# Four-layer graph attention network over a batch of 128-node graphs

A Trainium2 kernel in raw Bass, and a series of changes to it. Each change is traced through the code, then its result is given.

Each engine runs its own program, and semaphores counted per graph order them. Setup splits `w1`, `w2` and `w_proj` into `hi` and `lo` parts for float32r matmuls and appends attention columns to them. `run_turns` then pipelines the graphs: a turn handles graph `step - skew` for skews 0 to 6 (SP loads at skew -1), with six prologue turns, a `Fori` loop unrolled six times, and tail turns. PE writes scores, transposes and products into `bank_a`, `bank_b`, `bank_c` and `bank_e`; Activation normalises, exponentiates and copies; DVE computes statistics, softmax arithmetic and residuals; Pool makes scales, masks and shifted scores; SP loads and stores. `after` waits for a count from `made`, which is the graph's index plus one, less `back`, and skips counts of zero or below.

## The inputs

The reference program's inputs, by name, type and shape:

~~~text
x: float32 [128, 128, 512]
adj: int32 [128, 128, 128]
L0_gnn_W: float32 [512, 512]
L0_gnn_a1: float32 [512, 1]
L0_gnn_a2: float32 [512, 1]
L1_gnn_W1: float32 [512, 1024]
L1_gnn_att_src1: float32 [4, 256]
L1_gnn_att_dst1: float32 [4, 256]
L1_gnn_b1: float32 [1024]
L1_gnn_W2: float32 [1024, 512]
L1_gnn_att_src2: float32 [1, 512]
L1_gnn_att_dst2: float32 [1, 512]
L1_gnn_b2: float32 [512]
L2_gnn_attn_w_src: float32 [512]
L2_gnn_attn_w_dst: float32 [512]
L2_gnn_attn_b: float32 [1]
L3_gnn_W_proj: float32 [512, 512]
L3_gnn_W_att: float32 [8, 128]
L3_gnn_b_att: float32 [8]
~~~

## The kernel

This version passes the check below.

~~~python
from contextlib import ExitStack
import concourse.bass as bass
from concourse import mybir
ALU = mybir.AluOpType
ACT = mybir.ActivationFunctionType
AX_X = mybir.AxisListType.X
F32 = mybir.dt.float32
F32R = mybir.dt.float32r
BF16 = mybir.dt.bfloat16
I32 = mybir.dt.int32
P = 128
SKEW = 6
UNROLL = 6
SLOPE = 0.2
BIG = 5.0e9
EPS = 1e-5
class Graph:
    def __init__(self, turn, skew):
        self.turn, self.skew = turn, skew
        self.offset = turn.step - skew
    @property
    def live(self):
        return self.turn.loop is not None or 0 <= self.offset < self.turn.graphs
    def slot(self, ring):
        return self.offset % ring
    def made(self, back=0):
        return self.turn.value(UNROLL, self.offset + 1 - back)
    def turns_of(self, ring, each, back=0):
        return self.turn.value(UNROLL // ring * each, ((self.offset - back) // ring + 1) * each)
    def index(self):
        return self.turn.value(UNROLL, self.offset)
class Turn:
    def __init__(self, eng, graphs, step, loop=None, kept=None):
        self.eng, self.graphs, self.step, self.loop, self.kept = eng, graphs, step, loop, kept
    def graph(self, skew):
        return Graph(self, skew)
    def value(self, scale, add):
        if self.loop is None:
            return add
        if (scale, add) not in self.kept:
            self.kept[scale, add] = self.eng.snap(self.loop * scale + add)
        return self.kept[scale, add]
def after(eng, sem, value):
    if isinstance(value, int) and value <= 0:
        return
    eng.wait_ge(sem, value)
def after_apart(eng, sem, value, passed):
    after(eng, sem, value)
    if not isinstance(value, int):
        eng.sem_inc(passed, 1)
def run_turns(eng, graphs, turn_body, before=0):
    turns = graphs + SKEW
    loops = (graphs - SKEW) // UNROLL
    for n in range(SKEW):
        turn_body(Turn(eng, graphs, n))
    if loops > 1:
        with eng.Fori(0, loops) as loop:
            kept = {}
            for j in range(UNROLL):
                turn_body(Turn(eng, graphs, SKEW + j, loop, kept))
    else:
        loops = 0
    for n in range(SKEW + loops * UNROLL, turns):
        turn_body(Turn(eng, graphs, n))
def build(nc, x, adj, a0_w, a0_a1, a0_a2, w1, att_src1, att_dst1, b1, w2, att_src2, att_dst2, b2,
          attn_src, attn_dst, attn_b, w_proj, w_att, b_att, ident_in, out):
    G, N, D = x.shape
    H1, F1 = att_src1.shape
    D1 = H1 * F1
    H3 = w_att.shape[0]
    K3 = w_att.shape[1] // 2
    assert N == P and D == 512 and D1 % P == 0 and H3 * K3 == D
    C = D // P
    C1 = D1 // P
    E1 = D1 + 2 * H1
    B1 = E1 // 3
    E2 = D + 4
    B2 = E2 // 2
    B3 = D // 2 + H3
    HB = H3 // 2
    KA = K3 + 1
    NMIN = 96
    assert E1 % 6 == 0 and B1 <= 512
    with ExitStack() as ctx:
        def sb(name, shape, dt=F32):
            return ctx.enter_context(nc.sbuf_tensor(name, shape, dt))
        def psum(name, shape):
            return ctx.enter_context(nc.psum_tensor(name, shape, F32))
        sems = {}
        def sem(name):
            if name not in sems:
                sems[name] = ctx.enter_context(nc.semaphore(name))
            return sems[name]
        ident = sb("ident", [P, P])
        nident = sb("nident", [P, P])
        identb = sb("identb", [P, P], BF16)
        offdiag = sb("offdiag", [P, P], BF16)
        nhalf = sb("nhalf", [P, 1])
        w1_hi = sb("w1_hi", [P, C, E1], F32R)
        w1_lo = sb("w1_lo", [P, C, E1], F32R)
        w2_hi = sb("w2_hi", [P, C1, E2], F32R)
        w2_lo = sb("w2_lo", [P, C1, E2], F32R)
        w3_hi = sb("w3_hi", [P, C, 2 * B3], F32R)
        w3_lo = sb("w3_lo", [P, C, 2 * B3], F32R)
        b1_row = sb("b1_row", [P, E1])
        b2_row = sb("b2_row", [P, E2])
        s_row = {0: sb("s_row0", [P, D]), 2: sb("s_row2", [P, D])}
        t_row = {0: sb("t_row0", [P, D]), 2: sb("t_row2", [P, D])}
        attn_b_all = sb("attn_b_all", [P, 1])
        b_att_all = sb("b_att_all", [P, H3])
        XR, MR, X1R, X3R, OR = 3, 6, 3, 2, 2
        x_in = sb("x_in", [P, XR, D])
        adj_in = sb("adj_in", [P, XR, P], I32)
        mask = sb("mask", [P, MR, P], BF16)
        mask_loop = sb("mask_loop", [P, MR, P], BF16)
        x1 = sb("x1", [P, X1R, D])
        x2 = sb("x2", [P, D])
        x3 = sb("x3", [P, X3R, D])
        out_sb = sb("out_sb", [P, OR, D])
        h = [sb(f"h{i}", [P, D]) for i in range(4)]
        bn = [sb(f"bn{i}", [P, 6]) for i in range(4)]
        mv = [sb(f"mv{i}", [P, 2]) for i in range(4)]
        rs = [sb(f"rs{i}", [P, 3]) for i in range(4)]
        st = {i: sb(f"st{i}", [P, 2]) for i in (0, 2)}
        product = sb("product", [P, 2, D])
        one = ("L0", "L1b", "L2")
        nl1 = {k: sb(f"nl_{k}", [P, 2, P]) for k in one}
        nm1 = {k: sb(f"nm_{k}", [P, 1]) for k in one}
        p1 = {k: sb(f"p_{k}", [P, P]) for k in one}
        pT1 = {k: sb(f"pT_{k}", [P, P]) for k in one}
        sum1 = {k: sb(f"sum_{k}", [P, 2]) for k in one}
        hT_hi = {k: sb(f"hT_hi{k}", [P, D], F32R) for k in (1, 3)}
        hT_lo = {k: sb(f"hT_lo{k}", [P, D], F32R) for k in (1, 3)}
        xl = sb("xl", [P, E1])
        nlB = sb("nlB", [P, 2, H1, P])
        nmB = sb("nmB", [P, H1])
        dB = sb("dB", [P, H1, P])
        pB = sb("pB", [P, H1, P])
        sumB = sb("sumB", [P, 2, H1])
        pTB = sb("pTB", [P, H1, P])
        elu = sb("elu", [P, C1, P])
        g1 = sb("g1", [P, C1, P])
        g_hi = sb("g_hi", [P, C1, P], F32R)
        g_lo = sb("g_lo", [P, C1, P], F32R)
        xl2 = sb("xl2", [P, E2])
        xa = sb("xa", [P, H3 * KA + NMIN - KA])
        st3 = sb("st3", [P, 2, H3])
        nlE = sb("nlE", [P, H3, P])
        nmE = sb("nmE", [P, H3])
        pE = sb("pE", [P, H3, P])
        pTE = sb("pTE", [P, H3, P])
        rcE = sb("rcE", [P, 2, HB])
        rE = sb("rE", [P, D])
        bank_a = psum("bank_a", [P, 512])
        bank_b = psum("bank_b", [P, 3, 512])
        bank_c = psum("bank_c", [P, 2, 512])
        bank_e = psum("bank_e", [P, 2, 512])
        xa_heads = xa[:, 0:H3 * KA].rearrange("p (h k) -> p h k", h=H3)
        stage = [nlB[:].rearrange("p a h n -> p (a h n)"), elu[:].rearrange("p c n -> p (c n)")]
        att1 = [pE[:].rearrange("p h n -> p (h n)"), pTE[:].rearrange("p h n -> p (h n)")]
        att2 = [x_in[:, 0, :], x_in[:, 1, :]]
        att3 = [x1[:, 0, :], x1[:, 1, :]]
        multiplied = nlE[:].rearrange("p h n -> p (h n)")
        ext = sb("ext", [P, 2, 16])
        w_chunks = [("w1", c) for c in range(C)] + [("w2", c) for c in range(C1)] + [("w3", c) for c in range(C)]
        a0_stage = x3
        block = ctx.enter_context(nc.Block())
        def w_parts(kind):
            if kind == "w1":
                return w1_hi, w1_lo, [(0, 0, D1)], (D1, D1 + H1), H1, att1
            if kind == "w2":
                return w2_hi, w2_lo, [(0, 0, D)], (D, D + 1), 1, att2
            return w3_hi, w3_lo, [(0, 0, D // 2), (B3, D // 2, D // 2)], (D // 2, D // 2 + B3), H3, att3
        w_dram = {"w1": w1.rearrange("(c p) n -> c p n", p=P), "w2": w2.rearrange("(c p) n -> c p n", p=P),
                  "w3": w_proj.rearrange("(c p) n -> c p n", p=P)}
        w_cols = {"w1": D1, "w2": D, "w3": D}
        @block.sync
        def _(sp):
            consts_in, w_in = sem("consts_in"), [sem("w_in0"), sem("w_in1")]
            def row(src):
                return src.rearrange("(a n) -> a n", a=1)
            sp.dma_start(ident[:], ident_in).then_inc(consts_in, 16)
            for dst, src in (
                (att1[1][:, 0:D1], row(att_src1.rearrange("h f -> (h f)"))),
                (att1[0][:, 0:D1], row(att_dst1.rearrange("h f -> (h f)"))),
                (att2[1], att_src2), (att2[0], att_dst2),
                (b1_row[:, 0:D1], row(b1)), (b2_row[:, 0:D], row(b2)),
                (s_row[2][:], row(attn_src)), (t_row[2][:], row(attn_dst)),
                (attn_b_all[:], row(attn_b)), (b_att_all[:], row(b_att)),
            ):
                sp.dma_start(dst, src.to_broadcast([P, src.shape[1]])).then_inc(consts_in, 16)
            for i in range(2):
                src = w_att[:, i * K3:(i + 1) * K3].rearrange("(a h) k -> a h k", a=1)
                sp.dma_start(att3[i].rearrange("p (h k) -> p h k", h=H3),
                             src.to_broadcast([P, H3, K3])).then_inc(consts_in, 16)
            sp.dma_start(st3[:, 0, 0:C], a0_a1.rearrange("(p c) a -> p (c a)", p=P)).then_inc(consts_in, 16)
            sp.dma_start(st3[:, 1, 0:C], a0_a2.rearrange("(p c) a -> p (c a)", p=P)).then_inc(consts_in, 16)
            for c in range(C):
                dst = (x3[:, c, :] if c < 2 else out_sb[:, c - 2, :])
                sp.dma_start(dst, a0_w.rearrange("(p c) f -> c p f", p=P)[c]).then_inc(consts_in, 16)
            for n, (kind, c) in enumerate(w_chunks):
                after(sp, sem("w_split"), n - 1)
                sp.dma_start(stage[n % 2][:, 0:w_cols[kind]], w_dram[kind][c]).then_inc(w_in[n % 2], 16)
            after(sp, sem("w_split"), len(w_chunks))
            def load(g):
                s = g.slot(XR)
                after(sp, sem("x1_made"), g.made(XR))
                after(sp, sem("mask_made"), g.made(XR))
                sp.dma_start(x_in[:, s, :], x[g.index()]).then_inc(sem(f"x_loaded{s}"), 16)
                sp.dma_start(adj_in[:, s, :], adj[g.index()]).then_inc(sem(f"x_loaded{s}"), 16)
            def store(g):
                s = g.slot(OR)
                after(sp, sem("out_made"), g.made())
                sp.dma_start(out[g.index()], out_sb[:, s, :]).then_inc(sem(f"out_stored{s}"), 16)
            ahead = Turn(sp, G, 0).graph(0)
            load(ahead)
            def turn(t):
                g = t.graph(-1)
                if t.loop is not None or g.live:
                    load(g)
                if t.graph(6).live:
                    store(t.graph(6))
            run_turns(sp, G, turn)
            for s in range(OR):
                after(sp, sem(f"out_stored{s}"), 16 * len(range(s, G, OR)))
        @block.tensor
        def _(pe):
            mm = nc.tensor.matmul
            after(pe, sem("consts_in"), 16 * CONSTS)
            for i in range(2):
                for c in range(C):
                    w = x3[:, c, :] if c < 2 else out_sb[:, c - 2, :]
                    last = mm(bank_e[:, i, :], st3[:, i, c:c + 1].to_broadcast([P, P]), w,
                              start=(c == 0), stop=(c == C - 1))
            last.then_inc(sem("u0_made"), 1)
            after(pe, sem("setup_done"), 3)
            def masks_and_t(bank, mask_l, mask_r, t_cols):
                heads = len(t_cols)
                mm(bank[:, 0:heads * P], mask_l, mask_r, start=True, stop=False)
                for k, t_col in enumerate(t_cols):
                    last = mm(bank[:, k * P:(k + 1) * P], t_col.to_broadcast([P, P]), nident[:],
                              start=False, stop=(k == heads - 1))
                return last
            def direct(m, heads):
                if heads == 1:
                    return identb[:], m
                return identb[:], m.rearrange("p (a n) -> p a n", a=1).to_broadcast([P, heads, P])
            def turned(m, heads):
                if heads == 1:
                    return m, identb[:]
                return m, identb[:].rearrange("p (a n) -> p a n", a=1).to_broadcast([P, heads, P])
            def to_columns(bank, src):
                for c in range(C):
                    last = nc.tensor.transpose(bank[:, c * P:(c + 1) * P], src[:, c * P:(c + 1) * P], ident[:])
                return last
            def project(banks, width, chunks, total, hi, lo, w_hi, w_lo):
                for c in chunks:
                    for n, (a, w) in enumerate(((hi, w_hi), (hi, w_lo), (lo, w_hi))):
                        for b in range(len(banks)):
                            last = mm(banks[b][:, 0:width], a(c), w[:, c, b * width:(b + 1) * width],
                                      start=(c == 0 and n == 0), stop=(c == total - 1 and n == 2))
                return last
            def turn(t):
                A, B, Cg, Dg, E, Z = [t.graph(k) for k in (1, 2, 3, 4, 5, 6)]
                if Z.live:
                    for i in range(2):
                        after(pe, sem(f"L3_exp{i}"), Z.made())
                        for k in range(HB):
                            head = i * HB + k
                            last = nc.tensor.transpose(bank_e[:, i, k * P:(k + 1) * P], pE[:, head, :], ident[:])
                        last.then_inc(sem(f"L3_turned{i}"), 1)
                if A.live:
                    after(pe, sem("st_made0"), A.made())
                    after(pe, sem("masks_made"), A.made())
                    if t.loop is None:
                        after(pe, sem("x1_made"), A.made(1))
                    after(pe, sem("x3_made"), A.made(4))
                    m_l, m_r = direct(mask[:, A.slot(MR), :], 1)
                    masks_and_t([bank_a][0], m_l, m_r, [st[0][:, 1:2]]).then_inc(sem("L0_scores"), 1)
                if Z.live:
                    for i in range(2):
                        after(pe, sem(f"L3_pT{i}"), Z.made())
                        for k in range(HB):
                            head = i * HB + k
                            last = mm(bank_e[:, i, k * KA:k * KA + NMIN], pTE[:, head, :],
                                      xa[:, head * KA:head * KA + NMIN], start=True, stop=True)
                    last.then_inc(sem("L3_out"), 1)
                if B.live:
                    after(pe, sem("h_made1"), B.made())
                    after(pe, sem("L1a_pT"), B.made(1))
                    to_columns(bank_b[:, 2, :], h[1][:]).then_inc(sem("L1a_hT"), 1)
                if A.live:
                    after(pe, sem("L0_exp"), A.made())
                    nc.tensor.transpose(bank_a[:, 0:P], p1["L0"][:], ident[:]).then_inc(sem("L0_turned"), 1)
                if Cg.live:
                    if t.loop is None and t.step == 3:
                        after(pe, sem("w_split"), C + C1)
                    after(pe, sem("g_lo_first"), Cg.made())
                    after(pe, sem("x2_made"), Cg.made(1))
                    project([bank_c[:, 0, :], bank_c[:, 1, :]], B2, range(C1 // 2), C1,
                            lambda c: g_hi[:, c, :], lambda c: g_lo[:, c, :], w2_hi, w2_lo)
                if B.live:
                    if t.loop is None and t.step == 2:
                        after(pe, sem("w_split"), C)
                    after(pe, sem("L1a_hT_lo"), B.made())
                    after(pe, sem("g_made_last"), B.made(1))
                    project([bank_b[:, b, :] for b in range(3)], B1, range(C), C,
                            lambda c: hT_hi[1][:, c * P:(c + 1) * P], lambda c: hT_lo[1][:, c * P:(c + 1) * P],
                            w1_hi, w1_lo).then_inc(sem("L1a_xl"), 1)
                if A.live:
                    after(pe, sem("L0_pT"), A.made())
                    mm(bank_a[:], pT1["L0"][:], h[0][:], start=True, stop=True).then_inc(sem("L0_out"), 1)
                if E.live:
                    after(pe, sem("h_made3"), E.made())
                    after(pe, sem("out_read"), E.made(1))
                    to_columns(bank_e[:, 0, :], h[3][:]).then_inc(sem("L3_hT"), 1)
                if B.live:
                    after(pe, sem("xl_made"), B.made())
                    m_l, m_r = turned(mask_loop[:, B.slot(MR), :], H1)
                    masks_and_t(bank_b[:, 2, :], m_l, m_r,
                                [xl[:, D1 + H1 + k:D1 + H1 + k + 1] for k in range(H1)]).then_inc(sem("L1a_scores"), 1)
                if Dg.live:
                    after(pe, sem("st_made2"), Dg.made())
                    if A.live:
                        after(pe, sem("x1_made"), A.made())
                    else:
                        after(pe, sem("x3_made"), Dg.made(1))
                    m_l, m_r = direct(mask_loop[:, Dg.slot(MR), :], 1)
                    masks_and_t(bank_a, m_l, m_r, [st[2][:, 1:2]]).then_inc(sem("L2_scores"), 1)
                if Cg.live:
                    after(pe, sem("g_lo_last"), Cg.made())
                    project([bank_c[:, 0, :], bank_c[:, 1, :]], B2, range(C1 // 2, C1), C1,
                            lambda c: g_hi[:, c, :], lambda c: g_lo[:, c, :], w2_hi, w2_lo).then_inc(sem("L1b_xl"), 1)
                if E.live:
                    if t.loop is None and t.step == 5:
                        after(pe, sem("w_split"), len(w_chunks))
                    after(pe, sem("L3_hT_lo"), E.made())
                    project([bank_e[:, 0, :], bank_e[:, 1, :]], B3, range(C), C,
                            lambda c: hT_hi[3][:, c * P:(c + 1) * P], lambda c: hT_lo[3][:, c * P:(c + 1) * P],
                            w3_hi, w3_lo).then_inc(sem("L3_xl"), 1)
                if Dg.live:
                    after(pe, sem("L2_exp"), Dg.made())
                    nc.tensor.transpose(bank_a[:, 0:P], p1["L2"][:], ident[:]).then_inc(sem("L2_turned"), 1)
                if Cg.live:
                    after(pe, sem("xl2_made"), Cg.made())
                    m_l, m_r = turned(mask_loop[:, Cg.slot(MR), :], 1)
                    masks_and_t(bank_c[:, 0, :], m_l, m_r, [xl2[:, D + 1:D + 2]]).then_inc(sem("L1b_scores"), 1)
                if Dg.live:
                    after(pe, sem("L2_pT"), Dg.made())
                    mm(bank_a[:], pT1["L2"][:], h[2][:], start=True, stop=True).then_inc(sem("L2_out"), 1)
                def scores3(i):
                    if E.live:
                        after(pe, sem("xa_made"), E.made())
                        m_l, m_r = direct(mask[:, E.slot(MR), :], HB)
                        masks_and_t(bank_e[:, i, :], m_l, m_r,
                                    [st3[:, 1, i * HB + k:i * HB + k + 1] for k in range(HB)])\
                            .then_inc(sem(f"L3_scores{i}"), 1)
                scores3(0)
                if B.live:
                    after(pe, sem("L1a_prob"), B.made())
                    for k in range(H1):
                        last = nc.tensor.transpose(bank_b[:, 2, k * P:(k + 1) * P], pB[:, k, :], ident[:])
                    last.then_inc(sem("L1a_turned"), 1)
                scores3(1)
                if Cg.live:
                    after(pe, sem("L1b_exp"), Cg.made())
                    nc.tensor.transpose(bank_c[:, 0, 0:P], p1["L1b"][:], ident[:]).then_inc(sem("L1b_turned"), 1)
                if B.live:
                    after(pe, sem("L1a_pT"), B.made())
                    for c in range(C1):
                        bank, at = c // (C1 // 2), c % (C1 // 2)
                        last = mm(bank_b[:, bank, at * P:(at + 1) * P], xl[:, c * P:(c + 1) * P],
                                  pTB[:, c * P // F1, :], start=(at == 0), stop=(at == C1 // 2 - 1))
                        if at == C1 // 2 - 1:
                            last.then_inc(sem(f"L1a_out{bank}"), 1)
                if Cg.live:
                    after(pe, sem("L1b_pT"), Cg.made())
                    mm(bank_c[:, 1, :], pT1["L1b"][:], xl2[:, 0:D], start=True, stop=True)\
                        .then_inc(sem("L1b_out"), 1)
            run_turns(pe, G, turn)
        @block.scalar
        def _(act):
            activation = nc.scalar.activation
            for n, (kind, c) in enumerate(w_chunks):
                hi, lo, cols, (s_at, t_at), heads, att = w_parts(kind)
                after(act, sem("w_in0" if n % 2 == 0 else "w_in1"), 16 * (n // 2 + 1))
                for to, frm, count in cols:
                    activation(hi[:, c, to:to + count], stage[n % 2][:, frm:frm + count], ACT.Copy)\
                        .then_inc(sem("w_hi"), 1)
                after(act, sem("ext_made"), n + 1)
                activation(hi[:, c, s_at:s_at + heads], ext[:, n % 2, 0:heads], ACT.Copy).then_inc(sem("w_hi"), 1)
                activation(hi[:, c, t_at:t_at + heads], ext[:, n % 2, 8:8 + heads], ACT.Copy).then_inc(sem("w_hi"), 1)
                if kind == "w2":
                    activation(hi[:, c, D + 2:E2], ext[:, n % 2, 8:10], ACT.Copy, scale=0.0).then_inc(sem("w_hi"), 1)
            def norm(layer, g, free):
                src = {0: x_in[:, g.slot(XR), :], 1: x1[:, g.slot(X1R), :], 2: x2[:], 3: x3[:, g.slot(X3R), :]}[layer]
                after(act, sem(f"rs_made{layer}"), g.made())
                after(act, sem(free[0]), g.made(free[1]))
                activation(h[layer][:], src, ACT.Relu, bias=rs[layer][:, 2:3], scale=rs[layer][:, 1:2])\
                    .then_inc(sem(f"h_made{layer}"), 1)
            def exp_one(key, g):
                after(act, sem(f"{key}_min"), g.made())
                after(act, sem(f"{key}_turned"), g.made(1))
                after(act, sem(f"{key}_recip"), g.made(1))
                activation(p1[key][:], nl1[key][:, 1, :], ACT.Exp, bias=nm1[key][:], scale=-1.0,
                           accum_out=sum1[key][:, 0:1]).then_inc(sem(f"{key}_exp"), 1)
            def pT_one(key, g, bank):
                after(act, sem(f"{key}_turned"), g.made())
                after(act, sem(f"{key}_out"), g.made(1))
                activation(pT1[key][:], bank, ACT.Copy).then_inc(sem(f"{key}_pT"), 1)
            def turn(t):
                N0, A, B, Cg, Dg, E, Z = [t.graph(k) for k in range(7)]
                if Z.live:
                    for i in range(2):
                        after(act, sem(f"L3_turned{i}"), Z.made())
                        after(act, sem("L3_out"), Z.made(1))
                        activation(pTE[:, i * HB:(i + 1) * HB, :],
                                   bank_e[:, i, :].rearrange("p (k n) -> p k n", k=HB), ACT.Copy)\
                            .then_inc(sem(f"L3_pT{i}"), 1)
                if Dg.live:
                    norm(2, Dg, ("L2_out", 1))
                if A.live:
                    exp_one("L0", A)
                if B.live:
                    after(act, sem("L1a_hT"), B.made())
                    after(act, sem("L1a_xl"), B.made(1))
                    activation(hT_hi[1][:], bank_b[:, 2, :], ACT.Copy).then_inc(sem("L1a_hT_hi"), 1)
                if A.live:
                    pT_one("L0", A, bank_a[:, 0:P])
                if E.live:
                    after(act, sem("L3_hT"), E.made())
                    after(act, sem("L3_xl"), E.made(1))
                    activation(hT_hi[3][:], bank_e[:, 0, :], ACT.Copy).then_inc(sem("L3_hT_hi"), 1)
                if N0.live:
                    norm(0, N0, ("L0_out", 1))
                if A.live:
                    norm(1, A, ("L1a_hT", 1))
                if Dg.live:
                    exp_one("L2", Dg)
                    pT_one("L2", Dg, bank_a[:, 0:P])
                if B.live:
                    after(act, sem("L1a_shifted"), B.made())
                    after(act, sem("L1a_prob"), B.made(1))
                    activation(dB[:], dB[:], ACT.Exp, scale=-1.0).then_inc(sem("L1a_exp"), 1)
                if E.live:
                    after(act, sem("st3_made"), E.made())
                    after(act, sem("L3_out"), E.made(1))
                    src = bank_e[:, :, 0:D // 2].rearrange("p b (k n) -> p b k n", k=HB)
                    activation(xa_heads[:, :, 0:K3].rearrange("p (b k) n -> p b k n", b=2), src, ACT.Copy)\
                        .then_inc(sem("xa_made"), 1)
                if Cg.live:
                    exp_one("L1b", Cg)
                if B.live:
                    after(act, sem("L1a_turned"), B.made())
                    after(act, sem("L1a_out1"), B.made(1))
                    activation(pTB[:], bank_b[:, 2, :].rearrange("p (k n) -> p k n", k=H1), ACT.Copy)\
                        .then_inc(sem("L1a_pT"), 1)
                if Cg.live:
                    pT_one("L1b", Cg, bank_c[:, 0, 0:P])
                if Dg.live:
                    norm(3, Dg, ("L3_hT", 1))
                def elu_exp(i):
                    if B.live:
                        after(act, sem(f"L1a_out{i}"), B.made())
                        after(act, sem(("g_made_first", "g_made_last")[i]), B.made(1))
                        half = slice(i * (C1 // 2), (i + 1) * (C1 // 2))
                        activation(elu[:, half, :], bank_b[:, i, :].rearrange("p (c n) -> p c n", c=C1 // 2),
                                   ACT.Exp).then_inc(sem(f"elu_exp{i}"), 1)
                def g_high(i):
                    if B.live:
                        after(act, sem(("g_made_first", "g_made_last")[i]), B.made())
                        after(act, sem("L1b_xl"), B.made(1))
                        half = slice(i * (C1 // 2), (i + 1) * (C1 // 2))
                        activation(g_hi[:, half, :], g1[:, half, :], ACT.Copy).then_inc(sem(f"g_hi{i}"), 1)
                def exp3(i):
                    if E.live:
                        after(act, sem(f"L3_shifted{i}"), E.made())
                        after(act, sem(f"L3_turned{i}"), E.made(1))
                        activation(pE[:, i * HB:(i + 1) * HB, :], nlE[:, i * HB:(i + 1) * HB, :], ACT.Exp,
                                   scale=-1.0).then_inc(sem(f"L3_exp{i}"), 1)
                elu_exp(0)
                elu_exp(1)
                g_high(0)
                exp3(0)
                g_high(1)
                exp3(1)
            run_turns(act, G, turn)
        @block.vector
        def _(dve):
            tt, ts, stt = nc.vector.tensor_tensor, nc.vector.tensor_scalar, nc.vector.scalar_tensor_tensor
            after(dve, sem("consts_in"), 16 * CONSTS)
            ts(nident[:], ident[:], -1.0, None, ALU.mult).then_inc(sem("setup_done"), 1)
            nc.vector.tensor_copy(identb[:], ident[:]).then_inc(sem("setup_done"), 1)
            ts(offdiag[:], ident[:], -1.0, 1.0, ALU.mult, ALU.add).then_inc(sem("setup_vec"), 1)
            nc.vector.memset(nhalf[:], -0.5).then_inc(sem("setup_vec"), 1)
            ts(att1[0][:, 0:D1], att1[0][:, 0:D1], -1.0, None, ALU.mult).then_inc(sem("setup_vec"), 1)
            ts(att2[0], att2[0], -1.0, None, ALU.mult).then_inc(sem("setup_vec"), 1)
            ts(att3[0], att3[0], -1.0, None, ALU.mult).then_inc(sem("setup_vec"), 1)
            ts(s_row[2][:], s_row[2][:], -1.0, None, ALU.mult).then_inc(sem("setup_vec"), 1)
            nc.vector.memset(b1_row[:, D1:E1], 0.0).then_inc(sem("setup_vec"), 1)
            nc.vector.memset(b2_row[:, D:E2], 0.0).then_inc(sem("setup_vec"), 1)
            nc.vector.memset(xa[:], 1.0).then_inc(sem("setup_done"), 1)
            after(dve, sem("u0_made"), 1)
            ts(s_row[0][:], bank_e[:, 0, :], -1.0, None, ALU.mult).then_inc(sem("setup_vec"), 1)
            nc.vector.tensor_copy(t_row[0][:], bank_e[:, 1, :]).then_inc(sem("setup_vec"), 1)
            dve.wait_ge(sem("setup_vec"), 10)
            his = 0
            for n, (kind, c) in enumerate(w_chunks):
                hi, lo, cols, (s_at, t_at), heads, att = w_parts(kind)
                width = w_cols[kind]
                after(dve, sem("w_in0" if n % 2 == 0 else "w_in1"), 16 * (n // 2 + 1))
                after(dve, sem("w_split"), n)
                for i in range(2):
                    if i or n:
                        after(dve, sem("ext_sums"), 2 * n + i)
                    tt(multiplied[:, 0:width], stage[n % 2][:, 0:width], att[i][:, 0:width], ALU.mult)\
                        .then_inc(sem("ext_products"), 1)
                    after(dve, sem("ext_products"), 2 * n + i + 1)
                    last = nc.vector.tensor_reduce(
                        ext[:, n % 2, 8 * i:8 * i + heads],
                        multiplied[:, 0:width].rearrange("p (h k) -> p h k", h=heads), AX_X, ALU.add)
                    last.then_inc(sem("ext_sums"), 1)
                after(dve, sem("ext_sums"), 2 * n + 2)
                nc.vector.tensor_copy(ext[:, n % 2, 8 + heads:10], ext[:, n % 2, 0:2 - heads])\
                    .then_inc(sem("ext_made"), 1) if heads < 2 else \
                    nc.vector.memset(nm1["L0"][:], 0.0).then_inc(sem("ext_made"), 1)
                his += len(cols) + 2 + (kind == "w2")
                after(dve, sem("w_hi"), his)
                after(dve, sem("ext_made"), n + 1)
                parts = [(to, stage[n % 2][:, frm:frm + count], count) for to, frm, count in cols]
                parts += [(s_at, ext[:, n % 2, 0:heads], heads), (t_at, ext[:, n % 2, 8:8 + heads], heads)]
                if kind == "w2":
                    parts.append((D + 2, hi[:, c, D + 2:E2].bitcast(F32), 2))
                for k, (to, whole, count) in enumerate(parts):
                    last = tt(lo[:, c, to:to + count], whole, hi[:, c, to:to + count].bitcast(F32), ALU.subtract)
                last.then_inc(sem("w_split"), 1)
            after(dve, sem("w_split"), len(w_chunks))
            def stats(layer, g, src):
                nc.vector.bn_stats(bn[layer][:], src).then_inc(sem(f"bn_made{layer}"), 1)
                after(dve, sem(f"bn_made{layer}"), g.made())
                after_apart(dve, sem(f"rs_made{layer}"), g.made(1), sem("passed_dve"))
                nc.vector.bn_aggr(mv[layer][:], bn[layer][:]).then_inc(sem(f"mv_made{layer}"), 1)
            def score_columns(layer, g, scores):
                after(dve, sem(f"h_made{layer}"), g.made())
                after(dve, sem(scores), g.made(1))
                for i, (row, sign) in enumerate(((s_row, 1.0), (t_row, 1.0))):
                    last = nc.vector.tensor_tensor_reduce(product[:, i, :], h[layer][:], row[layer][:], sign, 0.0,
                                                          ALU.mult, ALU.add, st[layer][:, i:i + 1])
                last.then_inc(sem(f"st_made{layer}"), 1)
            def softmax_one(key, g, bank, ns, bias=None):
                after(dve, sem(f"{key}_scores"), g.made())
                after(dve, sem(f"{key}_exp"), g.made(1))
                if bias is None:
                    ts(nl1[key][:, 0, :], bank, ns, None, ALU.add).then_inc(sem(f"{key}_v"), 1)
                else:
                    ts(nl1[key][:, 0, :], bank, ns, bias, ALU.add, ALU.subtract).then_inc(sem(f"{key}_v"), 1)
                after(dve, sem(f"{key}_v"), g.made())
                stt(nl1[key][:, 1, :], nl1[key][:, 0, :], SLOPE, nl1[key][:, 0, :], ALU.mult, ALU.min)\
                    .then_inc(sem(f"{key}_nl"), 1)
                after(dve, sem(f"{key}_nl"), g.made())
                nc.vector.tensor_reduce(nm1[key][:], nl1[key][:, 1, :], AX_X, ALU.min).then_inc(sem(f"{key}_min"), 1)
            def recip_one(key, g):
                after(dve, sem(f"{key}_exp"), g.made())
                nc.vector.reciprocal(sum1[key][:, 1:2], sum1[key][:, 0:1]).then_inc(sem(f"{key}_recip"), 1)
            def residual(key, g, bank, src, dst, made):
                after(dve, sem(f"{key}_out"), g.made())
                after(dve, sem(f"{key}_recip"), g.made())
                stt(dst, bank, sum1[key][:, 1:2], src, ALU.mult, ALU.add).then_inc(sem(made), 1)
            def turn(t):
                N0, A, B, Cg, Dg, E, Z = [t.graph(k) for k in range(7)]
                if Dg.live:
                    after(dve, sem("x2_made"), Dg.made())
                    stats(2, Dg, x2[:])
                if A.live:
                    softmax_one("L0", A, bank_a[:, 0:P], st[0][:, 0:1])
                if Z.live:
                    after(dve, sem("L3_out"), Z.made())
                    wide = bank_e[:, :, 0:HB * KA].rearrange("p b (k n) -> p b k n", k=HB)
                    nc.vector.reciprocal(rcE[:], wide[:, :, :, K3]).then_inc(sem("L3_recip"), 1)
                    after(dve, sem("L3_recip"), Z.made())
                    after(dve, sem("out_made"), Z.made(1))
                    r4 = rE[:].rearrange("p (b k n) -> p b k n", b=2, k=HB)
                    rc4 = rcE[:].rearrange("p b (k a) -> p b k a", a=1).to_broadcast([P, 2, HB, K3])
                    tt(r4, wide[:, :, :, 0:K3], rc4, ALU.mult).then_inc(sem("out_read"), 1)
                    after(dve, sem("out_read"), Z.made())
                    after(dve, sem(f"out_stored{Z.slot(OR)}"), Z.turns_of(OR, 16, OR))
                    stt(out_sb[:, Z.slot(OR), :], rE[:], 0.0, x3[:, Z.slot(X3R), :], ALU.max, ALU.add)\
                        .then_inc(sem("out_made"), 1)
                if Dg.live:
                    score_columns(2, Dg, "L2_scores")
                if B.live:
                    after(dve, sem("L1a_hT_hi"), B.made())
                    after(dve, sem("L1a_xl"), B.made(1))
                    tt(hT_lo[1][:], bank_b[:, 2, :], hT_hi[1][:].bitcast(F32), ALU.subtract)\
                        .then_inc(sem("L1a_hT_lo"), 1)
                if A.live:
                    recip_one("L0", A)
                if N0.live:
                    after(dve, sem(f"x_loaded{N0.slot(XR)}"), N0.turns_of(XR, 32))
                    stats(0, N0, x_in[:, N0.slot(XR), :])
                    score_columns(0, N0, "L0_scores")
                if B.live:
                    after(dve, sem("L1a_xl"), B.made())
                    after(dve, sem("L1a_out1"), B.made(1))
                    tt(xl[:].rearrange("p (b n) -> p b n", b=3), bank_b[:, :, 0:B1],
                       b1_row[:].rearrange("p (b n) -> p b n", b=3), ALU.add).then_inc(sem("xl_made"), 1)
                if A.live:
                    after(dve, sem("h_made1"), A.made(3))
                    residual("L0", A, bank_a[:], x_in[:, A.slot(XR), :], x1[:, A.slot(X1R), :], "x1_made")
                    after(dve, sem("x1_made"), A.made())
                    stats(1, A, x1[:, A.slot(X1R), :])
                if E.live:
                    after(dve, sem("L3_hT_hi"), E.made())
                    after(dve, sem("L3_xl"), E.made(1))
                    tt(hT_lo[3][:], bank_e[:, 0, :], hT_hi[3][:].bitcast(F32), ALU.subtract)\
                        .then_inc(sem("L3_hT_lo"), 1)
                if B.live:
                    after(dve, sem("L1a_scores"), B.made())
                    after(dve, sem("L1a_shifted"), B.made(1))
                    ns = xl[:, D1:D1 + H1].rearrange("p (h a) -> p h a", a=1).to_broadcast([P, H1, P])
                    tt(nlB[:, 0], bank_b[:, 2, :].rearrange("p (h n) -> p h n", h=H1), ns, ALU.add)\
                        .then_inc(sem("L1a_v"), 1)
                    after(dve, sem("L1a_v"), B.made())
                    stt(nlB[:, 1], nlB[:, 0], SLOPE, nlB[:, 0], ALU.mult, ALU.min).then_inc(sem("L1a_nl"), 1)
                    after(dve, sem("L1a_nl"), B.made())
                    nc.vector.tensor_reduce(nmB[:], nlB[:, 1], AX_X, ALU.min).then_inc(sem("L1a_min"), 1)
                if Dg.live:
                    softmax_one("L2", Dg, bank_a[:, 0:P], st[2][:, 0:1], attn_b_all[:])
                if B.live:
                    after(dve, sem("L1a_exp"), B.made())
                    after(dve, sem("L1a_prob"), B.made(1))
                    nc.vector.tensor_reduce(sumB[:, 0, :], dB[:], AX_X, ALU.add).then_inc(sem("L1a_sum"), 1)
                    after(dve, sem("L1a_sum"), B.made())
                    nc.vector.reciprocal(sumB[:, 1, :], sumB[:, 0, :]).then_inc(sem("L1a_recip"), 1)
                if Dg.live:
                    recip_one("L2", Dg)
                if Cg.live:
                    after(dve, sem("L1b_xl"), Cg.made())
                    after(dve, sem("L1b_out"), Cg.made(1))
                    tt(xl2[:].rearrange("p (b n) -> p b n", b=2), bank_c[:, :, 0:B2],
                       b2_row[:].rearrange("p (b n) -> p b n", b=2), ALU.add).then_inc(sem("xl2_made"), 1)
                if E.live:
                    after(dve, sem("L3_xl"), E.made())
                    after(dve, sem("L3_scores1"), E.made(1))
                    tt(st3[:, 0, :], bank_e[:, 0, D // 2:B3], b_att_all[:], ALU.subtract).then_inc(sem("st3_s"), 1)
                    nc.vector.tensor_copy(st3[:, 1, :], bank_e[:, 1, D // 2:B3]).then_inc(sem("st3_made"), 1)
                if Dg.live:
                    after(dve, sem("out_made"), Dg.made(2))
                    residual("L2", Dg, bank_a[:], x2[:], x3[:, Dg.slot(X3R), :], "x3_made")
                    after(dve, sem("x3_made"), Dg.made())
                    stats(3, Dg, x3[:, Dg.slot(X3R), :])
                if Cg.live:
                    softmax_one("L1b", Cg, bank_c[:, 0, 0:P], xl2[:, D:D + 1])
                if E.live:
                    for i in range(2):
                        after(dve, sem(f"L3_scores{i}"), E.made())
                        after(dve, sem("L3_exp1"), E.made(1))
                        after(dve, sem("st3_s"), E.made())
                        half = slice(i * HB, (i + 1) * HB)
                        ns = st3[:, 0, half].rearrange("p (h a) -> p h a", a=1).to_broadcast([P, HB, P])
                        tt(nlE[:, half, :], bank_e[:, i, :].rearrange("p (h n) -> p h n", h=HB), ns, ALU.add)\
                            .then_inc(sem(f"L3_v{i}"), 1)
                if Cg.live:
                    recip_one("L1b", Cg)
                if E.live:
                    after(dve, sem("L3_v1"), E.made())
                    stt(nlE[:], nlE[:], SLOPE, nlE[:], ALU.mult, ALU.min).then_inc(sem("L3_nl"), 1)
                    after(dve, sem("L3_nl"), E.made())
                    nc.vector.tensor_reduce(nmE[:], nlE[:], AX_X, ALU.min).then_inc(sem("L3_min"), 1)
                if B.live:
                    for i, name in enumerate(("g_made_first", "g_made_last")):
                        half = slice(i * (C1 // 2), (i + 1) * (C1 // 2))
                        after(dve, sem(f"elu_exp{i}"), B.made())
                        ts(elu[:, half, :], elu[:, half, :], 1.0, -1.0, ALU.min, ALU.add)\
                            .then_inc(sem(f"elu_clamped{i}"), 1)
                        after(dve, sem(f"elu_clamped{i}"), B.made())
                        after(dve, sem("g_lo_last"), B.made(1))
                        tt(g1[:, half, :], bank_b[:, i, :].rearrange("p (c n) -> p c n", c=C1 // 2),
                           elu[:, half, :], ALU.max).then_inc(sem(name), 1)
                    after(dve, sem("g_hi0"), B.made())
                    half = slice(0, C1 // 2)
                    tt(g_lo[:, half, :], g1[:, half, :], g_hi[:, half, :].bitcast(F32), ALU.subtract)\
                        .then_inc(sem("g_lo_first"), 1)
                if Cg.live:
                    after(dve, sem("h_made2"), Cg.made(1))
                    residual("L1b", Cg, bank_c[:, 1, :], x1[:, Cg.slot(X1R), :], x2[:], "x2_made")
            run_turns(dve, G, turn)
        @block.gpsimd
        def _(pool):
            tt, ts = nc.gpsimd.tensor_tensor, nc.gpsimd.tensor_scalar
            pool.wait_ge(sem("setup_vec"), 10)
            pool.wait_ge(sem("w_split"), len(w_chunks))
            def scale_and_bias(layer, g):
                after(pool, sem(f"mv_made{layer}"), g.made())
                after_apart(pool, sem(f"h_made{layer}"), g.made(1), sem("passed_pool"))
                v, r, b = [rs[layer][:, k:k + 1] for k in range(3)]
                ts(v, mv[layer][:, 1:2], EPS, None, ALU.add).then_inc(sem(f"var_made{layer}"), 1)
                after(pool, sem(f"var_made{layer}"), g.made())
                tt(r, v, nhalf[:], ALU.pow).then_inc(sem(f"rstd_made{layer}"), 1)
                after_apart(pool, sem(f"rstd_made{layer}"), g.made(), sem("passed_pool"))
                ts(b, mv[layer][:, 0:1], r, -1.0, ALU.mult, ALU.mult).then_inc(sem(f"rs_made{layer}"), 1)
            def turn(t):
                N0, A, B, Cg, Dg, E, Z = [t.graph(k) for k in range(7)]
                if Dg.live:
                    scale_and_bias(2, Dg)
                if N0.live:
                    scale_and_bias(0, N0)
                    s, m = N0.slot(XR), N0.slot(MR)
                    after(pool, sem(f"x_loaded{s}"), N0.turns_of(XR, 32))
                    after_apart(pool, sem("L3_scores1"), N0.made(MR), sem("passed_pool"))
                    ts(mask[:, m, :], adj_in[:, s, :], -BIG, BIG, ALU.mult, ALU.add).then_inc(sem("mask_made"), 1)
                    after(pool, sem("mask_made"), N0.made())
                    tt(mask_loop[:, m, :], mask[:, m, :], offdiag[:], ALU.mult).then_inc(sem("masks_made"), 1)
                if A.live:
                    scale_and_bias(1, A)
                if B.live:
                    after(pool, sem("L1a_min"), B.made())
                    after(pool, sem("L1a_prob"), B.made(1))
                    nm = nmB[:].rearrange("p (h a) -> p h a", a=1).to_broadcast([P, H1, P])
                    tt(dB[:], nlB[:, 1], nm, ALU.subtract).then_inc(sem("L1a_shifted"), 1)
                    after(pool, sem("L1a_recip"), B.made())
                    after(pool, sem("L1a_turned"), B.made(1))
                    rc = sumB[:, 1, :].rearrange("p (h a) -> p h a", a=1).to_broadcast([P, H1, P])
                    tt(pB[:], dB[:], rc, ALU.mult).then_inc(sem("L1a_prob"), 1)
                if Dg.live:
                    scale_and_bias(3, Dg)
                if E.live:
                    for i in range(2):
                        half = slice(i * HB, (i + 1) * HB)
                        after(pool, sem("L3_min"), E.made())
                        nm = nmE[:, half].rearrange("p (h a) -> p h a", a=1).to_broadcast([P, HB, P])
                        tt(nlE[:, half, :], nlE[:, half, :], nm, ALU.subtract).then_inc(sem(f"L3_shifted{i}"), 1)
                if B.live:
                    after(pool, sem("g_hi1"), B.made())
                    after(pool, sem("L1b_xl"), B.made(1))
                    half = slice(C1 // 2, C1)
                    tt(g_lo[:, half, :], g1[:, half, :], g_hi[:, half, :].bitcast(F32), ALU.subtract)\
                        .then_inc(sem("g_lo_last"), 1)
            run_turns(pool, G, turn)
CONSTS = 19
_INS = ["x", "adj", "L0_gnn_W", "L0_gnn_a1", "L0_gnn_a2", "L1_gnn_W1", "L1_gnn_att_src1", "L1_gnn_att_dst1",
        "L1_gnn_b1", "L1_gnn_W2", "L1_gnn_att_src2", "L1_gnn_att_dst2", "L1_gnn_b2", "L2_gnn_attn_w_src",
        "L2_gnn_attn_w_dst", "L2_gnn_attn_b", "L3_gnn_W_proj", "L3_gnn_W_att", "L3_gnn_b_att"]
def program(arrays):
    import concourse.bacc as bacc
    import numpy as np
    nc = bacc.Bacc("TRN2", target_bir_lowering=False, num_devices=1)
    ins = {f"in_{name}": np.ascontiguousarray(arrays[name]) for name in _INS}
    ins["in_ident"] = np.eye(P, dtype=np.float32)
    aps = [nc.dram_tensor(n, a.shape, mybir.dt.from_np(a.dtype), kind="ExternalInput").ap() for n, a in ins.items()]
    out = nc.dram_tensor("out", arrays["x"].shape, F32, kind="ExternalOutput").ap()
    build(nc, *aps, out)
    return nc, ins
def kernel(**inputs):
    from concourse.bass_utils import run_bass_kernel_spmd
    nc, ins = program(inputs)
    r = run_bass_kernel_spmd(nc, [ins], core_ids=[0])
    return r.results[0]["out"]
~~~

## The check

Each version is built for the chip and then run in the instruction-level simulator with its race detector on. The run must end, and the outputs must be finite and agree with the reference within bounds. A version can fail by a data race (a PSUM bank conflict among them), a semaphore race, a deadlock, NaN or inf, wrong values, a read of memory that it has not written, or a refusal by the build. The simulator fills memory that was never written with NaN and refuses most reads of bytes that still belong to an earlier tile.

## Change 1, to the kernel above

~~~diff
--- before.py
+++ after.py
@@ -181,9 +181,9 @@
                 return src.rearrange("(a n) -> a n", a=1)
             sp.dma_start(ident[:], ident_in).then_inc(consts_in, 16)
             for dst, src in (
-                (att1[1][:, 0:D1], row(att_src1.rearrange("h f -> (h f)"))),
-                (att1[0][:, 0:D1], row(att_dst1.rearrange("h f -> (h f)"))),
-                (att2[1], att_src2), (att2[0], att_dst2),
+                (att1[0][:, 0:D1], row(att_src1.rearrange("h f -> (h f)"))),
+                (att1[1][:, 0:D1], row(att_dst1.rearrange("h f -> (h f)"))),
+                (att2[0], att_src2), (att2[1], att_dst2),
                 (b1_row[:, 0:D1], row(b1)), (b2_row[:, 0:D], row(b2)),
                 (s_row[2][:], row(attn_src)), (t_row[2][:], row(attn_dst)),
                 (attn_b_all[:], row(attn_b)), (b_att_all[:], row(b_att)),
~~~

The change exchanges the slots of `att1` and `att2`, so that the source vectors load into slot 0 and the destination vectors into slot 1. Two things are to be checked: whether the slot-0 vectors, negated and folded into the `s_at` columns, are those the reference adds per attending node, and whether the slot-1 vectors, which `masks_and_t` spreads through `nident`, are those it adds per neighbour.

The vector loop multiplies each weight chunk by `att[0]`, negated at setup, and by `att[1]`. The sums go into `ext` at 0 and 8, then into the `s_at` and `t_at` columns. After the projection, `xl[:, D1:D1 + H1]` is added along row i of `bank_b[:, 2, :]`, and the minimum and the sum run along that row. Slot 0 is thus the attending node's term. `turned` places `adj[j, i]` at row i, column j, so i is an edge's destination; the version it starts from gives it `att_dst1` and `att_dst2`. The exchange gives it the source vectors.

The slot-1 column is broadcast as `lhsT` against `nident`, which leaves minus node j's term in column j. The neighbour term was the source vector's and becomes the destination vector's.

Within a row the softmax weights follow the neighbour term, so every weight in L1a and L1b is taken from the wrong vector. Nineteen loads still feed `16 * CONSTS` and no wait moves. The run ends with finite outputs that disagree with the reference.

Verdict: it gives wrong values.

Result: the version gave wrong values.

~~~text
output 0 (128, 128, 512): relative error 5.152e-01 (under 2e-2 is asked for); farthest at (114, 117, 386): 6.826918125152588 for 0.6883517503738403
~~~

## Change 2, to the kernel above

~~~diff
--- before.py
+++ after.py
@@ -156,6 +156,7 @@
         bank_c = psum("bank_c", [P, 2, 512])
         bank_e = psum("bank_e", [P, 2, 512])
         xa_heads = xa[:, 0:H3 * KA].rearrange("p (h k) -> p h k", h=H3)
+        stage = elu[:].rearrange("p c n -> p (c n)")
         stage = [nlB[:].rearrange("p a h n -> p (a h n)"), elu[:].rearrange("p c n -> p (c n)")]
         att1 = [pE[:].rearrange("p h n -> p (h n)"), pTE[:].rearrange("p h n -> p (h n)")]
         att2 = [x_in[:, 0, :], x_in[:, 1, :]]
@@ -181,9 +182,9 @@
                 return src.rearrange("(a n) -> a n", a=1)
             sp.dma_start(ident[:], ident_in).then_inc(consts_in, 16)
             for dst, src in (
-                (att1[1][:, 0:D1], row(att_src1.rearrange("h f -> (h f)"))),
-                (att1[0][:, 0:D1], row(att_dst1.rearrange("h f -> (h f)"))),
-                (att2[1], att_src2), (att2[0], att_dst2),
+                (att1[0][:, 0:D1], row(att_src1.rearrange("h f -> (h f)"))),
+                (att1[1][:, 0:D1], row(att_dst1.rearrange("h f -> (h f)"))),
+                (att2[0], att_src2), (att2[1], att_dst2),
                 (b1_row[:, 0:D1], row(b1)), (b2_row[:, 0:D], row(b2)),
                 (s_row[2][:], row(attn_src)), (t_row[2][:], row(attn_dst)),
                 (attn_b_all[:], row(attn_b)), (b_att_all[:], row(b_att)),
@@ -193,11 +194,11 @@
                 src = w_att[:, i * K3:(i + 1) * K3].rearrange("(a h) k -> a h k", a=1)
                 sp.dma_start(att3[i].rearrange("p (h k) -> p h k", h=H3),
                              src.to_broadcast([P, H3, K3])).then_inc(consts_in, 16)
-            sp.dma_start(st3[:, 0, 0:C], a0_a1.rearrange("(p c) a -> p (c a)", p=P)).then_inc(consts_in, 16)
-            sp.dma_start(st3[:, 1, 0:C], a0_a2.rearrange("(p c) a -> p (c a)", p=P)).then_inc(consts_in, 16)
+            sp.dma_start(st3[:, 0, 0:C], a0_a1.rearrange("(c p) a -> p (c a)", p=P)).then_inc(consts_in, 16)
+            sp.dma_start(st3[:, 1, 0:C], a0_a2.rearrange("(c p) a -> p (c a)", p=P)).then_inc(consts_in, 16)
             for c in range(C):
                 dst = (x3[:, c, :] if c < 2 else out_sb[:, c - 2, :])
-                sp.dma_start(dst, a0_w.rearrange("(p c) f -> c p f", p=P)[c]).then_inc(consts_in, 16)
+                sp.dma_start(dst, a0_w.rearrange("(c p) f -> c p f", p=P)[c]).then_inc(consts_in, 16)
             for n, (kind, c) in enumerate(w_chunks):
                 after(sp, sem("w_split"), n - 1)
                 sp.dma_start(stage[n % 2][:, 0:w_cols[kind]], w_dram[kind][c]).then_inc(w_in[n % 2], 16)
@@ -264,7 +265,7 @@
                 A, B, Cg, Dg, E, Z = [t.graph(k) for k in (1, 2, 3, 4, 5, 6)]
                 if Z.live:
                     for i in range(2):
-                        after(pe, sem(f"L3_exp{i}"), Z.made())
+                        after(pe, sem("L3_exp"), 0 if t.loop is None and Z.turn is None else Z.turns_of(1, 2, 0) if i else Z.turns_of(1, 2, 0))
                         for k in range(HB):
                             head = i * HB + k
                             last = nc.tensor.transpose(bank_e[:, i, k * P:(k + 1) * P], pE[:, head, :], ident[:])
@@ -272,8 +273,6 @@
                 if A.live:
                     after(pe, sem("st_made0"), A.made())
                     after(pe, sem("masks_made"), A.made())
-                    if t.loop is None:
-                        after(pe, sem("x1_made"), A.made(1))
                     after(pe, sem("x3_made"), A.made(4))
                     m_l, m_r = direct(mask[:, A.slot(MR), :], 1)
                     masks_and_t([bank_a][0], m_l, m_r, [st[0][:, 1:2]]).then_inc(sem("L0_scores"), 1)
@@ -321,10 +320,8 @@
                                 [xl[:, D1 + H1 + k:D1 + H1 + k + 1] for k in range(H1)]).then_inc(sem("L1a_scores"), 1)
                 if Dg.live:
                     after(pe, sem("st_made2"), Dg.made())
-                    if A.live:
+                    if t.graph(1).live:
                         after(pe, sem("x1_made"), A.made())
-                    else:
-                        after(pe, sem("x3_made"), Dg.made(1))
                     m_l, m_r = direct(mask_loop[:, Dg.slot(MR), :], 1)
                     masks_and_t(bank_a, m_l, m_r, [st[2][:, 1:2]]).then_inc(sem("L2_scores"), 1)
                 if Cg.live:
@@ -544,6 +541,8 @@
                 after(dve, sem(f"h_made{layer}"), g.made())
                 after(dve, sem(scores), g.made(1))
                 for i, (row, sign) in enumerate(((s_row, 1.0), (t_row, 1.0))):
+                    if not i:
+                        after(dve, sem("product_done"), 0)
                     last = nc.vector.tensor_tensor_reduce(product[:, i, :], h[layer][:], row[layer][:], sign, 0.0,
                                                           ALU.mult, ALU.add, st[layer][:, i:i + 1])
                 last.then_inc(sem(f"st_made{layer}"), 1)
@@ -654,7 +653,7 @@
                 if E.live:
                     for i in range(2):
                         after(dve, sem(f"L3_scores{i}"), E.made())
-                        after(dve, sem("L3_exp1"), E.made(1))
+                        after(dve, sem("L3_exp"), E.turns_of(1, 2, 1))
                         after(dve, sem("st3_s"), E.made())
                         half = slice(i * HB, (i + 1) * HB)
                         ns = st3[:, 0, half].rearrange("p (h a) -> p h a", a=1).to_broadcast([P, HB, P])
@@ -692,7 +691,7 @@
             pool.wait_ge(sem("w_split"), len(w_chunks))
             def scale_and_bias(layer, g):
                 after(pool, sem(f"mv_made{layer}"), g.made())
-                after_apart(pool, sem(f"h_made{layer}"), g.made(1), sem("passed_pool"))
+                after(pool, sem(f"h_made{layer}"), g.made(1))
                 v, r, b = [rs[layer][:, k:k + 1] for k in range(3)]
                 ts(v, mv[layer][:, 1:2], EPS, None, ALU.add).then_inc(sem(f"var_made{layer}"), 1)
                 after(pool, sem(f"var_made{layer}"), g.made())
~~~

The change exchanges the `att1` and `att2` slots, regroups the `a0` loads as `(c p)`, drops two PE waits and one `sem_inc`, and makes PE and DVE wait on `L3_exp`. Two things are to be checked: whether the vectors in `att1[0]` and `att2[0]` are those the reference adds per attending node, and whether `L3_exp` is incremented to every count waited for.

`att1[0]` and `att2[0]` are negated and become the row term of L1a and L1b, whose row i is an edge's destination through `turned`. They now receive `att_src1` and `att_src2` where the version it starts from loads the destination vectors, so the values would be wrong.

`exp3` still adds to `sem(f"L3_exp{i}")`, and no line adds to `L3_exp`. In turn 6 PE's `Z.turns_of(1, 2, 0)` is 2 for graph 0, a count never reached, so PE would park. These are faults of a run, as is the dropped `x1_made` wait before graph 1's scores.

The build traces the SP block first. `a0_a1.rearrange("(c p) a -> p (c a)", p=P)` gives partition p the elements p, p+128, p+256 and p+384, so the source's last dimension has 4 elements at a step of 128. The old grouping gave 4p to 4p+3, at a step of 1. In this raw Bass kernel `dma_start` rejects a last dimension that is not contiguous unless the code declares it, and nothing here does. The chip would only move the elements slowly, but no program is built.

Verdict: the build refuses it.

Result: the version was refused by the build.

~~~text
ValueError: Your last dimension for in_L0_gnn_a1 ap.ap=[[1, 128], [128, 4]] isn't contiguous! This results in O(n) DMAs for 1 element each. Fix or silence with `dma_start(..., allow_slow_non_contiguous=True)` or `with nc.allow_non_contiguous_dma(reason=...)`, which add [1, 1] padding
  line 755, in kernel: nc, ins = program(inputs)
  line 751, in program: build(nc, *aps, out)
  line 178, in build: @block.sync
  line 197, in _: sp.dma_start(st3[:, 0, 0:C], a0_a1.rearrange("(c p) a -> p (c a)", p=P)).then_inc(consts_in, 16)
~~~

## Change 3, to the kernel above

~~~diff
--- before.py
+++ after.py
@@ -193,11 +193,11 @@
                 src = w_att[:, i * K3:(i + 1) * K3].rearrange("(a h) k -> a h k", a=1)
                 sp.dma_start(att3[i].rearrange("p (h k) -> p h k", h=H3),
                              src.to_broadcast([P, H3, K3])).then_inc(consts_in, 16)
-            sp.dma_start(st3[:, 0, 0:C], a0_a1.rearrange("(p c) a -> p (c a)", p=P)).then_inc(consts_in, 16)
-            sp.dma_start(st3[:, 1, 0:C], a0_a2.rearrange("(p c) a -> p (c a)", p=P)).then_inc(consts_in, 16)
+            sp.dma_start(st3[:, 0, 0:C], a0_a1.rearrange("(c p) a -> p (c a)", p=P)).then_inc(consts_in, 16)
+            sp.dma_start(st3[:, 1, 0:C], a0_a2.rearrange("(c p) a -> p (c a)", p=P)).then_inc(consts_in, 16)
             for c in range(C):
                 dst = (x3[:, c, :] if c < 2 else out_sb[:, c - 2, :])
-                sp.dma_start(dst, a0_w.rearrange("(p c) f -> c p f", p=P)[c]).then_inc(consts_in, 16)
+                sp.dma_start(dst, a0_w.rearrange("(c p) f -> c p f", p=P)[c]).then_inc(consts_in, 16)
             for n, (kind, c) in enumerate(w_chunks):
                 after(sp, sem("w_split"), n - 1)
                 sp.dma_start(stage[n % 2][:, 0:w_cols[kind]], w_dram[kind][c]).then_inc(w_in[n % 2], 16)
~~~

The change regroups the setup loads of `a0_a1`, `a0_a2` and `a0_w` from `(p c)` to `(c p)`, so that each chunk holds 128 consecutive rows. Two things are to be checked: whether `st3` and the `a0_w` chunks pair the same row on each partition in the `u0_made` matmuls, and whether the regrouped `st3` loads are legal DMAs that fill every element those matmuls read.

Chunk `c` of `a0_w` now puts row 128c+p on partition p, and `st3[:, i, c:c + 1]` holds element 128c+p there. Each matmul contracts over the 128 partitions, with `start` at c = 0 and `stop` at c = 3, so the group sums all 512 products. Rows and elements pair correctly; only the order of the sum differs from the old row 4p+c.

The two `st3` loads fill columns 0 to 3 on 128 partitions, all that the matmuls read. Their source gives partition p the elements p, p+128, p+256 and p+384: a last dimension of 4 elements at a step of 128. The old grouping gave 4p to 4p+3, one run of 16 bytes. The `a0_w` loads keep a contiguous last dimension `f`.

The Trainium skill's page "DMA: Bandwidth & Descriptors" says that a strided last dimension lowers to one descriptor per element. In this raw Bass kernel `dma_start` refuses such a pattern unless the code declares it, and the `a0_a1` line declares nothing. The chip would move these 512 elements correctly but slowly; the build stops at the first `st3` load.

Verdict: the build refuses it.

Result: the version was refused by the build.

~~~text
ValueError: Your last dimension for in_L0_gnn_a1 ap.ap=[[1, 128], [128, 4]] isn't contiguous! This results in O(n) DMAs for 1 element each. Fix or silence with `dma_start(..., allow_slow_non_contiguous=True)` or `with nc.allow_non_contiguous_dma(reason=...)`, which add [1, 1] padding
  line 756, in kernel: nc, ins = program(inputs)
  line 752, in program: build(nc, *aps, out)
  line 177, in build: @block.sync
  line 196, in _: sp.dma_start(st3[:, 0, 0:C], a0_a1.rearrange("(c p) a -> p (c a)", p=P)).then_inc(consts_in, 16)
~~~
